# A change to a kernel

A Trainium2 kernel in raw Bass. Each change is traced through the code before it is run; then its result is given, and at the end why.

## The inputs

The reference program's inputs, by name, type and shape:

~~~text
L0_attn_x: float32 [4, 1024, 128]
L0_attn_Wqkv: float32 [128, 384]
L0_attn_Wo: float32 [128, 128]
L0_attn_conv_w: float32 [128, 7]
L0_ffn_gate_W: float32 [128, 8]
L0_ffn_W1: float32 [8, 128, 64]
L0_ffn_b1: float32 [8, 64]
L0_ffn_W2: float32 [8, 64, 128]
L0_ffn_b2: float32 [8, 128]
L0_ffn_Ws1: float32 [128, 64]
L0_ffn_bs1: float32 [64]
L0_ffn_Ws2: float32 [64, 128]
L0_ffn_bs2: float32 [128]
L0_ffn_route_scale: float32 []
~~~

## The kernel

This version passes the check below. Parts that the changes do not touch are left out, as marked.

~~~python
from contextlib import ExitStack
import numpy as np
import concourse.bass as bass
from concourse import mybir
F32 = mybir.dt.float32
BF16 = mybir.dt.bfloat16
ALU = mybir.AluOpType
ACT = mybir.ActivationFunctionType
AX_X = mybir.AxisListType.X
P = 128
HEADS = 8
HD = P // HEADS
TAPS = 7
EXPERTS = 8
HID = 64
T = 1024
NT = T // P
HALF = 512
TPH = HALF // P
EPS = 1e-5
BIG = 3.0e38
PRE = 512
VPRE = 64
LOW = -1
TERMS = [128, 512, 256, 0, 1, 2, 4, 8, 16, 32, 64, LOW]
NM = len(TERMS)
M_LOW = TERMS.index(LOW)
M_128 = TERMS.index(128)
M_TILES = TERMS.index(512)
M_SHIFT = TERMS.index(1)
SHIFTS = TERMS[M_SHIFT:M_LOW]
NV = M_LOW
SLOTS, QUADS = 3, 4
POOL_PRODUCTS = ((1, 0), (1, 1), (2, 0))
TERM_BUFS = 4
CH = 5
N_DMA = 16
N_SHIFT_DMA = 16 * 2 * len(SHIFTS)
N_PSA_FULL, N_PSA_FREE = 16, 14
PSA_V_TOK, PSA_FK_TOK, PSA_SCORES, PSA_SCORES_T, PSA_X, PSA_K, PSA_Q, PSA_V = range(8)
PSA_AHEAD = 2 * 4
N_PRODUCTS = (4, 6, 8)
N_SOFTMAX_STEPS = 5
N_CONV_STEPS = 2 * TAPS - 1
N_FRONT = 3
N_HIDDEN = 4
X3, C4, LOGITS = range(N_FRONT)
N_GATE_STEPS = 24
def upto(b, per_batch, n):
    return b * per_batch + n
def filled(b, use, half):
    return upto(b, N_PSA_FULL, PSA_AHEAD + 2 * use + half + 1)
def psF_fill(u, use):
    return upto(u // 2, 2 * (N_FRONT + N_HIDDEN) + 1, (N_FRONT + N_HIDDEN) * (u % 2) + use)
def freed(b, use, half):
    return upto(b, N_PSA_FREE, PSA_AHEAD + 2 * (use - (use > PSA_SCORES_T)) + half + 1)
class Chain:
    def __init__(self, sem, per_batch):
        self.sem, self.per_batch = sem, per_batch
    def start(self, eng, b):
        self.eng, self.b, self.n = eng, b, 0
    def __call__(self, ins):
        self.n += 1
        ins.then_inc(self.sem, 1)
        self.eng.wait_ge(self.sem, upto(self.b, self.per_batch, self.n))
    def done(self):
        assert self.n == self.per_batch, (self.n, self.per_batch)
def block_kernel(nc, x, Wqkv, Wo, conv_w, gate_W, W1, b1, W2, b2, Ws1, bs1, Ws2, bs2, route_scale, out):
    B = x.shape[0]
    x_tok = x.rearrange("b (j p) c -> b p j c", p=P)
    out_tok = out.rearrange("b (j p) c -> b p j c", p=P)
    with ExitStack() as ctx:
        def sb(name, shape, dt=F32):
            return ctx.enter_context(nc.sbuf_tensor(name, shape, dt))
        def psum(name, shape, dt=F32):
            return ctx.enter_context(nc.psum_tensor(name, shape, dt))
        def sem(name):
            return ctx.enter_context(nc.semaphore(name))
# ... lines 79 to 102 left out
        yc = sb("yc", [P, NT, P])
        x2 = sb("x2", [P, NT, P])
        xn3 = sb("xn3", [P, NT, P])
# ... lines 106 to 111 left out
        ss2, var2, rstd2 = sb("ss2", [P, NT]), sb("var2", [P, NT]), sb("rstd2", [P, NT])
        ss3, var3, rstd3, nmr3 = sb("ss3", [P, NT]), sb("var3", [P, NT]), sb("rstd3", [P, NT]), sb("nmr3", [P, NT])
        ss4, var4, rstd4 = sb("ss4", [P, NT]), sb("var4", [P, NT]), sb("rstd4", [P, NT])
        squares = sb("squares", [P, NT, P])
# ... lines 116 to 128 left out
        qexp, fqT = sb("qexp", [P, T]), sb("fqT", [P, T])
# ... lines 130 to 174 left out
        conv_step, hT_ready, y_ready, yc_ready = sem("conv_step"), sem("hT_ready"), sem("y_ready"), sem("yc_ready")
        ss2_ready, x2_ready, ss3_ready, xn3_ready = sem("ss2_ready"), sem("x2_ready"), sem("ss3_ready"), sem("xn3_ready")
        front_full, front_free = sem("front_full"), sem("front_free")
        hidden_full, hidden_free = sem("hidden_full"), sem("hidden_free")
        gates_turned = sem("gates_turned")
        gate_spread, gated = sem("gate_spread"), sem("gated")
        gate_step, gT_ready, experts_summed = sem("gate_step"), sem("gT_ready"), sem("experts_summed")
        ss4_ready, out_ready = sem("ss4_ready"), sem("out_ready")
        softmax_chain = Chain(softmax_step, N_SOFTMAX_STEPS)
        conv_chain = Chain(conv_step, N_CONV_STEPS)
        def bank(tile):
            return tile // TPH, bass.ts(tile % TPH, P)
        def product(eng, s, q):
            off = TERMS[SLOTS * q + s]
            t0 = HALF if off == 512 else 0
            return eng.tensor_tensor(prods[:, QUADS * (s % 2) + q, t0:T], qT[:, t0:T],
                                     kT[:, PRE - off + t0:PRE - off + T], ALU.mult)
        def front(u, use):
            if u < 2 * B - 2:
                return psF[:, psF_fill(u, use) % 2, :]
            return psY[:] if use == C4 else psH[:]
        def hidden_bank(u, c):
            return psF[:, psF_fill(u, N_FRONT + c) % 2, :]
        def outputs(u):
            if u < 2 * B - 3:
                return psF[:, psF_fill(u, N_FRONT + N_HIDDEN) % 2, :] if u % 2 else psY[:]
            return psA[:, u % 2, :]
        block = ctx.enter_context(nc.Block())
        @block.sync
        def _(sp):
            sp.dma_start(x_in[:], x_tok[0]).then_inc(x_in_ld, 16)
            sp.dma_start(wqkv[:], Wqkv).then_inc(wqkv_ld, 16)
            sp.dma_start(cw[:], conv_w).then_inc(conv_ld, 16)
            sp.dma_start(wo[:], Wo).then_inc(wo_ld, 16)
            sp.dma_start(x_res[:], x_tok[0]).then_inc(x_res_ld, 16)
            sp.wait_ge(w_zeroed, 2)
            sp.dma_start(w1[:, 0:EXPERTS * HID].rearrange("d (e h) -> d e h", e=EXPERTS),
                         W1.rearrange("e d h -> d e h")).then_inc(ffn_ld, 16)
            sp.dma_start(w1[:, 4 * P:4 * P + EXPERTS], gate_W).then_inc(ffn_ld, 16)
            sp.dma_start(w1[:, 4 * P + HID:5 * P], Ws1).then_inc(ffn_ld, 16)
            sp.dma_start(w2[:, 0:4, :], W2.rearrange("(c e) h n -> (e h) c n", e=2)).then_inc(ffn_ld, 16)
            for part in range(3):
                sp.dma_start(w2[8 * part:8 * part + 8, 4, :], b2).then_inc(ffn_ld, 16)
            sp.dma_start(w2[24:25, 4, :], bs2.rearrange("(a n) -> a n", a=1)).then_inc(ffn_ld, 16)
            sp.dma_start(w2[HID:P, 4, :], Ws2).then_inc(ffn_ld, 16)
            sp.dma_start(b1c[:], b1.rearrange("(c e) h -> (e h) c", e=2)).then_inc(ffn_ld, 16)
            sp.dma_start(bs1c[HID:P, :], bs1.rearrange("(h a) -> h a", a=1)).then_inc(ffn_ld, 16)
            sp.dma_start(rscale[:], route_scale.rearrange("(a n) -> a n", a=1).to_broadcast([P, 1])).then_inc(ffn_ld, 16)
            def load_next(b):
                sp.wait_ge(xn_ready, upto(b, NT, NT))
                sp.dma_start(x_in[:], x_tok[b + 1]).then_inc(x_in_ld, 16)
            def load_residual(b):
                sp.wait_ge(x2_ready, upto(b, NT, 0))
                sp.dma_start(x_res[:], x_tok[b]).then_inc(x_res_ld, 16)
            def shift_v(b):
                sp.wait_ge(psA_free, freed(b, PSA_V_TOK, 1))
                for n, off in enumerate(SHIFTS):
                    sp.dma_start(v_shift[off:P, n], v_tok[0:P - off]).then_inc(v_shifted, 16)
                    sp.dma_start(v_shift[0:off, n, 1:NT], v_tok[P - off:P, 0:NT - 1]).then_inc(v_shifted, 16)
            def store(u):
                sp.wait_ge(out_ready, upto(u, TPH, TPH))
                tiles = slice(u % 2 * TPH, (u % 2 + 1) * TPH)
                sp.dma_start(out_tok[u // 2][:, tiles], y_out[:, tiles]).then_inc(out_stored[u % 2], 16)
            for b in range(B + 1):
                if b < B - 1:
                    load_next(b)
                if b < B:
                    shift_v(b)
                if 1 <= b < B:
                    load_residual(b)
                if b:
                    store(2 * b - 2)
                    store(2 * b - 1)
            for half in range(2):
                sp.wait_ge(out_stored[half], upto(B, N_DMA, 0))
        N_FFN_LD = 16 * 12
        @block.gpsimd
        def _(pool):
# ... lines 253 to 297 left out
            def rstd_of(var, src, scale, rstd, step, value, cols):
                nc.gpsimd.tensor_scalar(var[:, cols], src, scale, EPS, ALU.mult, ALU.add).then_inc(step, 1)
                pool.wait_ge(step, value)
                return nc.gpsimd.tensor_tensor(rstd[:, cols], var[:, cols], neg_half[:, cols], ALU.pow)
            def ln1(b):
                pool.wait_ge(stats1, upto(b, 1, 1))
                if b >= 3:
                    pool.wait_ge(ln3_ready, 2 * (b - 2))
                nc.gpsimd.tensor_scalar(neg_mean[:, b % 3, :], mv[:, :, 0], -1.0, 0.0, ALU.mult, ALU.add)
                rstd_of(var1, mv[:, :, 1], 1.0, rstd1, ln1_step, upto(b, 2, 1), slice(0, NT)).then_inc(ln1_step, 1)
                pool.wait_ge(ln1_step, upto(b, 2, 2))
                nc.gpsimd.tensor_tensor(nmr1[:], neg_mean[:, b % 3, :], rstd1[:], ALU.mult).then_inc(ln1_ready, 1)
            def products(b, slots):
                for s in slots:
                    if s == 1:
                        pool.wait_ge(psA_free, freed(b - 1, PSA_Q, 1))
                        pool.wait_ge(y_ready, upto(b, 2, 0))
                    else:
                        pool.wait_ge(group_summed, upto(b, 2, 1))
                    for q in range(QUADS):
                        if (s, q) in POOL_PRODUCTS:
                            product(nc.gpsimd, s, q).then_inc(pool_prod_ready, 1)
            def conv_start(b):
                pool.wait_ge(psA_free, freed(b - 1, PSA_V, 1))
                if b == 0:
                    pool.wait_ge(conv_ld, 16)
                else:
                    pool.wait_ge(hT_ready, upto(b, 2, 0))
                conv_chain.start(pool, b)
                conv_chain(nc.gpsimd.tensor_scalar(convT[:], vT[:, VPRE:VPRE + T], cw[:, TAPS - 1:TAPS], 0.0,
                                                   ALU.mult, ALU.add))
            def conv_taps(b, shifts):
                for shift in shifts:
                    conv_chain(nc.gpsimd.tensor_scalar(tapT[:], vT[:, VPRE - shift:VPRE - shift + T],
                                                       cw[:, TAPS - 1 - shift:TAPS - shift], 0.0,
                                                       ALU.mult, ALU.add))
                    conv_chain(nc.gpsimd.tensor_tensor(convT[:], convT[:], tapT[:], ALU.add))
            def ln2(u):
                pool.wait_ge(ss2_ready, u + 1)
                cols = slice(u % 2 * TPH, (u % 2 + 1) * TPH)
                rstd_of(var2, ss2[:, cols], 1.0 / P, rstd2, ln2_step, u + 1, cols).then_inc(ln2_ready, 1)
            def ln3(u):
                pool.wait_ge(ss3_ready, u + 1)
                cols = slice(u % 2 * TPH, (u % 2 + 1) * TPH)
                rstd_of(var3, ss3[:, cols], 1.0 / P, rstd3, ln3_step, upto(u, 2, 1), cols).then_inc(ln3_step, 1)
                pool.wait_ge(ln3_step, upto(u, 2, 2))
                nc.gpsimd.tensor_tensor(nmr3[:, cols], neg_mean[:, u // 2 % 3, cols], rstd3[:, cols],
                                        ALU.mult).then_inc(ln3_ready, 1)
            def ln4(u):
                pool.wait_ge(ss4_ready, u + 1)
                cols = slice(u % 2 * TPH, (u % 2 + 1) * TPH)
                rstd_of(var4, ss4[:, cols], 1.0 / P, rstd4, ln4_step, u + 1, cols).then_inc(ln4_ready, 1)
# ... lines 350 to 352 left out
            for b in range(B + 1):
                attn, ffn, more = b < B, b >= 1, b < B - 1
                u0, u1 = 2 * b - 2, 2 * b - 1
                if ffn:
                    ln2(u1)
                if attn:
                    products(b, (1,))
                if more:
                    ln1(b + 1)
                if attn:
                    conv_start(b)
                if ffn and attn:
                    ln3(u1)
                if attn:
                    products(b, (2,))
                    conv_taps(b, (1, 2, 3, 4))
                if ffn and attn:
                    ln4(u0)
                if attn:
                    conv_taps(b, (5, 6))
                    conv_chain.done()
                    ln2(2 * b)
                    ln3(2 * b)
                if ffn and attn:
                    ln4(u1)
                if not attn:
                    ln3(u1)
                    ln4(u0)
                    ln4(u1)
        @block.scalar
        def _(act):
            def copy(dst, src):
                return nc.scalar.activation(dst, src, ACT.Copy)
            def evacuate(b, use, half, dst):
                act.wait_ge(psA_full, filled(b, use, half))
                copy(dst, psA[:, half, :]).then_inc(psA_free, 1)
            def normalise1(b):
                act.wait_ge(ln1_ready, upto(b, 1, 1))
                if b:
                    act.wait_ge(xn_kept, upto(b - 1, 1, 1))
                for j in range(NT):
                    nc.scalar.activation(xn[:, j, :], x_in[:, j, :], ACT.Identity, bias=nmr1[:, j:j + 1],
                                         scale=rstd1[:, j:j + 1]).then_inc(xn_ready, 1)
            def keep_normed(b):
                act.wait_ge(yc_ready, upto(b, 2, 0))
                copy(xn_res[:], xn[:]).then_inc(xn_kept, 1)
            def evacuate_x(b):
                for half in range(2):
                    evacuate(b - 1, PSA_X, half, xnT[:, bass.ts(half, HALF)])
            def evacuate_k(b):
                for half in range(2):
                    evacuate(b - 1, PSA_K, half, kT[:, PRE + half * HALF:PRE + (half + 1) * HALF])
            def evacuate_q(b):
                for half in range(2):
                    evacuate(b - 1, PSA_Q, half, qT[:, bass.ts(half, HALF)])
            def evacuate_v(b):
                act.wait_ge(conv_step, upto(b, N_CONV_STEPS, 0))
                for half in range(2):
                    evacuate(b - 1, PSA_V, half, vT[:, VPRE + half * HALF:VPRE + (half + 1) * HALF])
            def features(b):
                act.wait_ge(psA_free, freed(b - 1, PSA_Q, 1))
                nc.scalar.activation(kexp[:], kT[:, PRE:PRE + T], ACT.Exp)
                nc.scalar.activation(fkT[:], kT[:, PRE:PRE + T], ACT.Relu).then_inc(k_feat, 1)
                nc.scalar.activation(qexp[:], qT[:], ACT.Exp)
                act.wait_ge(low_used, b)
                nc.scalar.activation(fqT[:], qT[:], ACT.Relu).then_inc(q_feat, 1)
            def token_major_v(b):
                act.wait_ge(terms_ready, upto(b, NT, 0))
                for half in range(2):
                    evacuate(b, PSA_V_TOK, half, v_tok[:, half * TPH:(half + 1) * TPH, :].rearrange("p j c -> p (j c)"))
            def token_major_fk(b):
                for half in range(2):
                    evacuate(b, PSA_FK_TOK, half, fk_tok[:, half * TPH:(half + 1) * TPH, :].rearrange("p j c -> p (j c)"))
            def scores(b):
                for half in range(2):
                    evacuate(b, PSA_SCORES, half, scoresT[:, bass.ts(half, HALF)])
            def exponentials(b):
                act.wait_ge(logit_ready, upto(b, 1, 1))
                nc.scalar.activation(prob[:], logit[:], ACT.Exp, scale=float(HD) ** -0.5).then_inc(prob_ready, 1)
            def unit_tiles(u):
                return range(u % 2 * TPH, (u % 2 + 1) * TPH)
            def half_cols(u):
                return bass.ts(u % 2, HALF)
            def norm2(u):
                act.wait_ge(yc_ready, u + 1)
                if u >= 2:
                    act.wait_ge(ss4_ready, u - 1)
                for j in unit_tiles(u):
                    last = nc.scalar.activation(squares[:, j, :], yc[:, j, :], ACT.Square, accum_out=ss2[:, j:j + 1])
                last.then_inc(ss2_ready, 1)
            def norm3_squares(u):
                for n, j in enumerate(unit_tiles(u)):
                    act.wait_ge(x2_ready, upto(u, TPH, n + 1))
                    last = nc.scalar.activation(squares[:, j, :], x2[:, j, :], ACT.Square,
                                                bias=neg_mean[:, u // 2 % 3, j:j + 1], accum_out=ss3[:, j:j + 1])
                last.then_inc(ss3_ready, 1)
            def normalise3(u):
                act.wait_ge(ln3_ready, u + 1)
                for j in unit_tiles(u):
                    last = nc.scalar.activation(xn3[:, j, :], x2[:, j, :], ACT.Identity, bias=nmr3[:, j:j + 1],
                                                scale=rstd3[:, j:j + 1])
                last.then_inc(xn3_ready, 1)
            def evacuate_x3(u):
                act.wait_ge(front_full, upto(u, N_FRONT, 1))
                copy(x3T[:, half_cols(u)], front(u, X3)).then_inc(front_free, 1)
            def gate_logits(u):
                act.wait_ge(front_full, upto(u, N_FRONT, 2))
                copy(gate_shared[:, half_cols(u)], front(u, C4)).then_inc(front_free, 1)
                act.wait_ge(front_full, upto(u, N_FRONT, 3))
                if u:
                    act.wait_ge(gate_step, upto(u, N_GATE_STEPS, 0))
                nc.scalar.activation(gexp[:], front(u, LOGITS)[:, 0:TPH * EXPERTS].rearrange("p (j e) -> p j e", e=EXPERTS),
                                     ACT.Exp, scale=-1.0).then_inc(front_free, 1)
            def hidden(u):
                if u == 0:
                    act.wait_ge(ffn_ld, N_FFN_LD)
                nc.scalar.activation(hid[HID:P, 4, half_cols(u)], gate_shared[HID:P, half_cols(u)], ACT.Gelu,
                                     bias=bs1c[HID:P, :])
                for c in range(4):
                    act.wait_ge(hidden_full, upto(u, N_HIDDEN, c + 1))
                    nc.scalar.activation(hid[:, c, half_cols(u)], hidden_bank(u, c), ACT.Gelu,
                                         bias=b1c[:, c:c + 1]).then_inc(hidden_free, 1)
            def gates_expert_major(u):
                act.wait_ge(gates_turned, u + 1)
                parts = psG[0:24, 1, :].bitcast(BF16)[:, 0:HALF]
                copy(gT[:], parts).then_inc(gT_ready, 1)
                copy(hid[0:24, 4, half_cols(u)], parts).then_inc(gT_ready, 1)
            def norm4(u):
                act.wait_ge(experts_summed, u + 1)
                y = outputs(u)
                for n, j in enumerate(unit_tiles(u)):
                    last = nc.scalar.activation(squares[:, j, :], y[:, bass.ts(n, P)], ACT.Square, accum_out=ss4[:, j:j + 1])
                last.then_inc(ss4_ready, 1)
            normalise1(0)
            evacuate_x(0)
            evacuate_k(0)
            evacuate_q(0)
            features(0)
            evacuate_v(0)
            for b in range(B + 1):
                attn, ffn, more = b < B, b >= 1, b < B - 1
                u0, u1 = 2 * b - 2, 2 * b - 1
                if attn:
                    token_major_v(b)
                if ffn:
                    norm2(u1)
                if attn:
# ... lines 500 to 502 left out
                    if ffn:
                        gate_logits(u0)
                    keep_normed(b)
                    if ffn:
                        norm3_squares(u1)
                        hidden(u0)
                    scores(b)
                    if ffn:
                        gates_expert_major(u0)
                    if more:
                        normalise1(b + 1)
                    exponentials(b)
                    if ffn:
                        normalise3(u1)
                        norm4(u0)
                        evacuate_x3(u1)
                        gate_logits(u1)
                    if more:
                        evacuate_x(b + 1)
                    if ffn:
                        hidden(u1)
                    if more:
                        evacuate_k(b + 1)
                        evacuate_q(b + 1)
                    if b == 0:
                        features(b + 1)
                    norm2(2 * b)
                    if ffn:
                        gates_expert_major(u1)
                    if not more:
                        norm3_squares(2 * b)
                        normalise3(2 * b)
                    if more and b:
                        features(b + 1)
                    if more:
                        evacuate_v(b + 1)
                        norm3_squares(2 * b)
                    if ffn:
                        norm4(u1)
                    if more:
                        normalise3(2 * b)
                else:
                    evacuate_x3(u0)
                    norm3_squares(u1)
                    gate_logits(u0)
                    normalise3(u1)
                    evacuate_x3(u1)
                    gate_logits(u1)
                    hidden(u0)
                    gates_expert_major(u0)
                    hidden(u1)
                    gates_expert_major(u1)
                    norm4(u0)
                    norm4(u1)
        @block.vector
        def _(dve):
            nc.vector.memset(w1[:, 4 * P:5 * P], 0.0).then_inc(w_zeroed, 1)
            nc.vector.memset(w2[:, 4, :], 0.0).then_inc(w_zeroed, 1)
            nc.vector.memset(hid[0:32, 4, :], 1.0)
            nc.vector.memset(hid[32:HID, 4, :], 0.0)
            nc.vector.memset(ksum_sel[:], 0.0).then_inc(zeros_set, 1)
            def stats(b):
                dve.wait_ge(x_in_ld, upto(b, N_DMA, 16))
                for j in range(NT):
                    last = nc.vector.bn_stats(bn[:, j, :], x_in[:, j, :])
                last.then_inc(bn_done, 1)
                dve.wait_ge(bn_done, upto(b, 1, 1))
                for j in range(NT):
                    last = nc.vector.bn_aggr(mv[:, j, :], bn[:, j, :])
                last.then_inc(stats1, 1)
            def centre_weights():
                dve.wait_ge(consts_ready, 1)
                nc.vector.tensor_copy(identb[:], ident[:])
                dve.wait_ge(wo_ld, 16)
                nc.vector.tensor_reduce(row_mean[:, 0:1], wo[:], AX_X, ALU.add)
                dve.wait_ge(ffn_ld, N_FFN_LD)
                nc.vector.tensor_reduce(row_mean[:, 1:1 + CH], w2[:], AX_X, ALU.add).then_inc(w_means, 1)
                dve.wait_ge(w_means, 1)
                nc.vector.tensor_scalar(row_mean[:], row_mean[:], 1.0 / P, None, ALU.mult).then_inc(w_means, 1)
                dve.wait_ge(w_means, 2)
                nc.vector.tensor_scalar(wo[:], wo[:], row_mean[:, 0:1], None, ALU.subtract)
                nc.vector.tensor_tensor(w2[:], w2[:], row_mean[:, 1:1 + CH].unsqueeze(2).to_broadcast([P, CH, P]),
                                        ALU.subtract).then_inc(w_centred, 1)
            def key_features(b):
                dve.wait_ge(k_feat, upto(b, 1, 1))
                nc.vector.scalar_tensor_tensor(out=fkT[:], in0=kexp[:], scalar=1.0, in1=fkT[:], op0=ALU.min,
                                               op1=ALU.add, accum_out=ksum[:]).then_inc(fk_ready, 1)
            def query_features(b):
                dve.wait_ge(q_feat, upto(b, 1, 1))
                nc.vector.scalar_tensor_tensor(out=fqT[:], in0=qexp[:], scalar=1.0, in1=fqT[:], op0=ALU.min,
                                               op1=ALU.add).then_inc(fq_ready, 1)
            def products(b, s):
                if s == 0:
                    dve.wait_ge(psA_free, freed(b - 1, PSA_Q, 1))
                if s == 2:
                    dve.wait_ge(group_summed, upto(b, 2, 1))
                for q in range(QUADS):
                    if TERMS[SLOTS * q + s] != LOW and (s, q) not in POOL_PRODUCTS:
                        product(nc.vector, s, q).then_inc(prod_ready, 1)
            def linear_state(b):
                dve.wait_ge(fk_ready, upto(b, 1, 1))
                nc.vector.tensor_scalar(ksum_sel[:, 16:16 + HEADS], head_sel[:], ksum[:], None, ALU.mult)
                dve.wait_ge(kv_summed, upto(b, 1, 1))
                nc.vector.tensor_tensor(kv[:], psY[:, 0:P], head_mask[:], ALU.mult).then_inc(kv_ready, 1)
            def softmax_logits(b):
                dve.wait_ge(psA_full, filled(b, PSA_SCORES_T, 1))
# ... lines 609 to 612 left out
                for half in range(2):
                    ins = nc.vector.tensor_tensor(
                        logit[:, half * TPH:(half + 1) * TPH].rearrange("p j (q s) h -> p (j q) (s h)", s=SLOTS),
                        psA[:, half, :].rearrange("p (r c) -> p r c", c=32)[:, :, 0:SLOTS * HEADS],
                        mask[:, half * TPH:(half + 1) * TPH].rearrange("p j (q s) h -> p (j q) (s h)", s=SLOTS),
                        ALU.add)
                    ins.then_inc(scores_read, 1)
                dve.wait_ge(scores_read, upto(b, 2, 2))
# ... lines 621 to 623 left out
            def softmax_weights(b):
                dve.wait_ge(prob_ready, upto(b, 1, 1))
                softmax_chain(nc.vector.tensor_reduce(den[:], prob[:].rearrange("p j m h -> p j h m"), AX_X, ALU.add))
                softmax_chain(nc.vector.reciprocal(rden[:], den[:]))
                softmax_chain(nc.vector.tensor_tensor(wgt[:], prob[:],
                                                      rden[:].unsqueeze(2).to_broadcast([P, NT, NM, HEADS]),
                                                      ALU.mult))
                softmax_chain(nc.vector.reciprocal(wgt[:, :, M_LOW, :], zden[:]))
            def weigh_low(b):
                dve.wait_ge(low_ready, upto(b, 1, 1))
                w = wgt[:, :, M_LOW, :].unsqueeze(3).to_broadcast([P, NT, HEADS, HD])
                ins = nc.vector.tensor_tensor(low_terms.rearrange("p j (h d) -> p j h d", d=HD),
                                              psG[:].rearrange("p a (j h d) -> p (a j) h d", h=HEADS, d=HD),
                                              w, ALU.mult)
                ins.then_inc(low_used, 1)
            def weigh(b, j):
# ... lines 640 to 644 left out
                def term(m0, m1, src):
                    w = wgt[:, j, m0:m1, :].unsqueeze(3).to_broadcast([P, m1 - m0, HEADS, HD])
                    dst = terms[:, j % TERM_BUFS, m0:m1, :].rearrange("p m (h d) -> p m h d", d=HD)
                    return nc.vector.tensor_tensor(dst, src.rearrange("p m (h d) -> p m h d", d=HD), w, ALU.mult)
                if n > 1:
                    term(M_TILES + 3 - n, M_TILES + 3, v_tok[:, j - 2 * (n - 1):j + 1:2, :])
                else:
                    term(M_TILES + 2, M_TILES + 3, v_tok[:, j:j + 1, :])
                if j >= 1:
                    term(M_128, M_128 + 1, v_tok[:, j - 1:j, :])
                term(M_SHIFT, M_LOW, v_shift[:, :, j, :]).then_inc(terms_ready, 1)
            def add_conv(b, half):
                dve.wait_ge(terms_summed, upto(b, NT, TPH * (half + 1)))
                dve.wait_ge(conv_step, upto(b, N_CONV_STEPS, N_CONV_STEPS))
                cols = bass.ts(half, HALF)
                nc.vector.tensor_tensor(hT[:, cols], psH[:], convT[:, cols], ALU.add).then_inc(hT_ready, 1)
            def add_normed(b, half):
                dve.wait_ge(y_ready, upto(b, 2, half + 1))
                dve.wait_ge(xn_kept, upto(b, 1, 1))
                tiles = slice(half * TPH, (half + 1) * TPH)
                nc.vector.tensor_tensor(yc[:, tiles, :], psY[:].rearrange("p (j c) -> p j c", c=P),
                                        xn_res[:, tiles, :], ALU.add).then_inc(yc_ready, 1)
            def residual(u):
                b, half = u // 2, u % 2
                dve.wait_ge(x_res_ld, upto(b, N_DMA, 16))
                dve.wait_ge(ln2_ready, u + 1)
                if b:
                    dve.wait_ge(out_ready, upto(u - 1, TPH, 0))
                for j in range(half * TPH, (half + 1) * TPH):
                    nc.vector.scalar_tensor_tensor(out=x2[:, j, :], in0=yc[:, j, :], scalar=rstd2[:, j:j + 1],
                                                   in1=x_res[:, j, :], op0=ALU.mult, op1=ALU.add).then_inc(x2_ready, 1)
            def gates(u, steps):
                bc = [P, TPH, EXPERTS]
                den_, sig, score, eq, cand, one1, rest, one2, both, g = (t[:] for t in gtmp)
                m1, c1, m2, c2, msum, mrec = (t[:] for t in gmax)
                tt, ts, red = nc.vector.tensor_tensor, nc.vector.tensor_scalar, nc.vector.tensor_reduce
                rec, copy = nc.vector.reciprocal, nc.vector.tensor_copy
                def spread(t):
                    return t.unsqueeze(2).to_broadcast(bc)
                for n in steps:
                    if n == 0:
                        dve.wait_ge(front_free, upto(u, N_FRONT, 3))
                    if n or u:
                        dve.wait_ge(gate_step, upto(u, N_GATE_STEPS, n))
                    if n == 0:
                        ins = ts(den_, gexp[:], 1.0, None, ALU.add)
                    elif n == 1:
                        ins = rec(sig, den_)
                    elif n == 2:
                        ins = ts(score, sig, rscale[:], None, ALU.mult)
                    elif n == 3:
                        ins = red(m1, score, AX_X, ALU.max)
                    elif n == 4:
                        ins = tt(eq, score, spread(m1), ALU.is_equal)
                    elif n == 5:
                        ins = tt(cand, eq, first_pref[:], ALU.mult)
                    elif n == 6:
                        ins = red(c1, cand, AX_X, ALU.max)
                    elif n == 7:
                        ins = tt(one1, cand, spread(c1), ALU.is_equal)
                    elif n == 8:
                        ins = nc.vector.scalar_tensor_tensor(out=rest, in0=one1, scalar=-BIG, in1=score,
                                                             op0=ALU.mult, op1=ALU.add)
                    elif n == 9:
                        ins = red(m2, rest, AX_X, ALU.max)
                    elif n == 10:
                        ins = tt(eq, rest, spread(m2), ALU.is_equal)
                    elif n == 11:
                        ins = tt(cand, eq, first_pref[:], ALU.mult)
                    elif n == 12:
                        ins = red(c2, cand, AX_X, ALU.max)
                    elif n == 13:
                        ins = tt(one2, cand, spread(c2), ALU.is_equal)
                    elif n == 14:
                        ins = tt(both, one1, one2, ALU.add)
                    elif n == 15:
                        ins = tt(both, both, score, ALU.mult)
                    elif n == 16:
                        ins = tt(msum, m1, m2, ALU.add)
                    elif n == 17:
                        ins = rec(mrec, msum)
                    elif n == 18:
                        ins = tt(g, both, spread(mrec), ALU.mult)
                    elif n == 19:
                        ins = copy(gparts[:, :, 0, :], g)
# ... lines 730 to 733 left out
                    elif n == 22:
                        ins = tt(cand, rest, gparts[:, :, 1, :], ALU.subtract)
                    else:
                        ins = copy(gparts[:, :, 2, :], cand)
                    ins.then_inc(gate_step, 1)
            def gate_hidden(u, chunks):
                cols = bass.ts(u % 2, HALF)
                for c in chunks:
                    dve.wait_ge(gate_spread, upto(u, 4, c + 1))
                    nc.vector.tensor_tensor(hid[:, c, cols], hid[:, c, cols], psG[:, c % 2, :],
                                            ALU.mult).then_inc(gated, 1)
            def finish(u):
                if u >= 2:
                    dve.wait_ge(out_stored[u % 2], upto(u // 2, N_DMA, 0))
                dve.wait_ge(ln4_ready, u + 1)
                for n in range(TPH):
                    j = u % 2 * TPH + n
                    y = outputs(u)[:, bass.ts(n, P)]
                    nc.vector.scalar_tensor_tensor(out=y_out[:, j, :], in0=y, scalar=rstd4[:, j:j + 1],
                                                   in1=x2[:, j, :], op0=ALU.mult, op1=ALU.add).then_inc(out_ready, 1)
            stats(0)
            dve.wait_ge(consts_ready, 1)
            dve.wait_ge(zeros_set, 1)
            for b in range(B + 1):
                attn, ffn, more = b < B, b >= 1, b < B - 1
                u0, u1 = 2 * b - 2, 2 * b - 1
                if attn:
                    products(b, 0)
                    if b == 0:
                        key_features(0)
                    if b >= 2:
                        finish(u0 - 1)
                    if more:
                        stats(b + 1)
                    query_features(b)
# ... lines 769 to 772 left out
                if attn:
# ... lines 774 to 787 left out
                    for j in range(NT):
                        weigh(b, j)
                        if ffn:
                            if j == 3:
                                finish(u0)
                            if 3 <= j <= 5:
                                gates(u1, range(8 * (j - 3), 8 * (j - 2)))
                        if j == TPH:
                            add_conv(b, 0)
                        if j == TPH + 1:
                            add_normed(b, 0)
                    residual(2 * b)
                    if ffn:
                        gate_hidden(u1, range(0, 2))
                    add_conv(b, 1)
                    if ffn:
                        gate_hidden(u1, range(2, 4))
                    if more:
                        key_features(b + 1)
                    add_normed(b, 1)
                    if ffn and not more:
                        finish(u1)
                else:
                    gates(u0, range(0, 24))
                    gate_hidden(u0, range(0, 4))
                    gates(u1, range(0, 24))
                    finish(u0)
                    gate_hidden(u1, range(0, 4))
                    finish(u1)
        @block.tensor
        def _(pe):
            def claim_psA(b, use, half):
                if use == PSA_X:
                    if b >= 0:
                        pe.wait_ge(scores_read, upto(b, 2, half + 1))
                elif use == PSA_V_TOK:
                    pe.wait_ge(psA_free, freed(b - 1, PSA_V, half))
                else:
                    pe.wait_ge(psA_free, freed(b, use - 1, half))
            def turn(b, use, src, later_half=None):
                for j in range(NT):
                    h, cols = bank(j)
                    if j == TPH and later_half:
                        pe.wait_ge(*later_half)
                    if j % TPH == 0:
                        claim_psA(b, use, h)
                    ins = pe.transpose(psA[:, h, cols], src(j), ident[:])
                    if j % TPH == TPH - 1:
                        ins.then_inc(psA_full, 1)
            def project(b, use, part):
                for half in range(2):
                    claim_psA(b, use, half)
                    pe.matmul(psA[:, half, :], wqkv[:, bass.ts(part, P)], xnT[:, bass.ts(half, HALF)],
                              start=True, stop=True).then_inc(psA_full, 1)
            def turn_x(b):
                pe.wait_ge(xn_ready, upto(b, NT, TPH if b == 0 else NT))
                turn(b - 1, PSA_X, lambda j: xn[:, j, :], later_half=(xn_ready, NT) if b == 0 else None)
            def project_k(b):
                project(b - 1, PSA_K, 1)
            def project_q(b):
                project(b - 1, PSA_Q, 0)
            def project_v(b):
                project(b - 1, PSA_V, 2)
            def token_major_v(b):
                turn(b, PSA_V_TOK, lambda j: vT[:, VPRE + j * P:VPRE + (j + 1) * P])
            def token_major_fk(b):
                pe.wait_ge(fk_ready, upto(b, 1, 1))
                turn(b, PSA_FK_TOK, lambda j: fkT[:, bass.ts(j, P)])
            def linear_state(b, first):
                if not first:
                    pe.wait_ge(yc_ready, upto(b, 2, 0))
                pe.wait_ge(psA_free, freed(b, PSA_FK_TOK, 1))
                for j in range(NT):
                    ins = pe.matmul(psY[:, 0:P], fk_tok[:, j, :], v_tok[:, j, :], start=(j == 0), stop=(j == NT - 1))
                ins.then_inc(kv_summed, 1)
# ... lines 863 to 886 left out
            def turn_scores(b):
                turn(b, PSA_SCORES_T, lambda j: scoresT[:, bass.ts(j, P)])
            def low(b):
                if b:
                    pe.wait_ge(gated, upto(b, 8, -4))
                for j in range(NT):
                    h, cols = bank(j)
                    ins = pe.matmul(psG[:, h, cols], fqT[:, bass.ts(j, P)], kv[:], start=True, stop=True)
                ins.then_inc(low_ready, 1)
            def sum_terms(b, j):
                pe.wait_ge(terms_ready, upto(b, NT, j + 1))
                if j % TPH == 0 and (b or j):
                    pe.wait_ge(hT_ready, upto(b, 2, j // TPH))
                dst = psH[:, bass.ts(j % TPH, P)]
                pe.matmul(dst, low_terms[:, j, :], ident[:], is_transpose=True, start=True, stop=False)
                live = [m for m in range(NV) if TERMS[m] < P or TERMS[m] // P <= j]
                for m in live:
                    ins = pe.matmul(dst, terms[:, j % TERM_BUFS, m, :], ident[:], is_transpose=True,
                                    start=False, stop=(m == live[-1]))
                ins.then_inc(terms_summed, 1)
            def output(b, half):
                pe.wait_ge(hT_ready, upto(b, 2, half + 1))
                if half:
                    pe.wait_ge(yc_ready, upto(b, 2, 1))
                elif b:
                    pe.wait_ge(out_ready, upto(2 * b - 1, TPH, 0))
                for j in range(TPH * half, TPH * (half + 1)):
                    ins = pe.matmul(psY[:, bass.ts(j % TPH, P)], hT[:, bass.ts(j, P)], wo[:], start=True, stop=True)
                ins.then_inc(y_ready, 1)
            def unit_tiles(u):
                return range(u % 2 * TPH, (u % 2 + 1) * TPH)
            def half_cols(u):
                return bass.ts(u % 2, HALF)
            def turn_x3(u):
                if u == 2 * B - 2:
                    pe.wait_ge(hT_ready, 2 * B)
                elif u == 2 * B - 1:
                    pe.wait_ge(front_free, upto(u, N_FRONT, 0))
                elif u:
                    pe.wait_ge(hidden_free, upto(u, N_HIDDEN, -(u % 2)))
                pe.wait_ge(xn3_ready, u + 1)
                for n, j in enumerate(unit_tiles(u)):
                    ins = pe.transpose(front(u, X3)[:, bass.ts(n, P)], xn3[:, j, :], ident[:])
                ins.then_inc(front_full, 1)
            def gate_logits(u):
                if u == 2 * B - 2:
                    pe.wait_ge(yc_ready, 2 * B)
                elif u < 2 * B - 2 and u % 2:
                    pe.wait_ge(hidden_free, upto(u, N_HIDDEN, 0))
                elif u < 2 * B - 2 and u:
                    pe.wait_ge(out_ready, upto(u, TPH, 0))
                pe.wait_ge(front_free, upto(u, N_FRONT, 1))
                pe.matmul(front(u, C4), w1[:, 4 * P:5 * P], x3T[:, half_cols(u)], start=True, stop=True).then_inc(front_full, 1)
            def turn_logits(u):
                pe.wait_ge(front_free, upto(u, N_FRONT, 2))
                for n, j in enumerate(unit_tiles(u)):
                    ins = pe.transpose(front(u, LOGITS)[:, bass.ts(n, EXPERTS)], gate_shared[0:EXPERTS, bass.ts(j, P)],
                                       ident[0:EXPERTS, 0:EXPERTS])
                ins.then_inc(front_full, 1)
            def hidden(u, chunks):
                for c in chunks:
                    if c >= 2 or u >= 2 * B - 2:
                        pe.wait_ge(hidden_free, upto(u, N_HIDDEN, c - 1))
                    else:
                        pe.wait_ge(front_free, upto(u, N_FRONT, c + 2))
                    pe.matmul(hidden_bank(u, c), w1[:, bass.ts(c, P)], x3T[:, half_cols(u)],
                              start=True, stop=True).then_inc(hidden_full, 1)
            def gates_expert_major(u, low_of):
                pe.wait_ge(low_used, low_of + 1)
                if u:
                    pe.wait_ge(gated, upto(u, 4, 0))
                pe.wait_ge(gate_step, upto(u, N_GATE_STEPS, N_GATE_STEPS))
                dst = psG[0:24, 1, :].bitcast(BF16)
                for n in range(TPH):
                    ins = pe.transpose(dst[:, bass.ts(n, P)], gparts[:, n].rearrange("p a e -> p (a e)"), identb[:])
                ins.then_inc(gates_turned, 1)
            def spread_gates(u, chunks):
                for c in chunks:
                    if c < 2:
                        pe.wait_ge(gT_ready, upto(u, 2, c + 1))
                    else:
                        pe.wait_ge(gated, upto(u, 4, c - 1))
                    pe.matmul(psG[:, c % 2, :], gate_sel[:, c, :], gT[:], start=True, stop=True).then_inc(gate_spread, 1)
            def experts_out(u):
                if u >= 2 * B - 3:
                    pe.wait_ge(scores_read, 2 * B)
                    if u == 2 * B - 1:
                        pe.wait_ge(out_ready, upto(u - 1, TPH, 0))
                elif u % 2:
                    pe.wait_ge(hidden_free, upto(u, N_HIDDEN, 3))
                else:
                    pe.wait_ge(kv_ready, u // 2 + 2)
                    pe.wait_ge(yc_ready, u + 2)
                dst = outputs(u)
                pe.wait_ge(hidden_free, upto(u, N_HIDDEN, 4))
                pe.wait_ge(gT_ready, upto(u, 2, 2))
                pe.wait_ge(gated, upto(u, 4, 4))
                for n, j in enumerate(unit_tiles(u)):
                    for c in range(CH):
                        ins = pe.matmul(dst[:, bass.ts(n, P)], hid[:, c, bass.ts(j, P)], w2[:, c, :],
                                        start=(c == 0), stop=(c == CH - 1))
                ins.then_inc(experts_summed, 1)
# ... lines 989 to 994 left out
            for b in range(B + 1):
                attn, ffn, more = b < B, b >= 1, b < B - 1
                u0, u1 = 2 * b - 2, 2 * b - 1
                if attn:
# ... lines 999 to 1006 left out
                    if ffn:
                        gate_logits(u0)
                        turn_logits(u0)
                        hidden(u0, range(0, 2))
                    sum_heads(b, 1)
                    if ffn:
                        hidden(u0, range(2, 4))
                    sum_heads(b, 2)
                    turn_scores(b)
                    if ffn:
                        gates_expert_major(u0, b - 1)
                        spread_gates(u0, range(4))
                    low(b)
                    if b == 0:
# ... lines 1021 to 1024 left out
                    if ffn:
                        turn_x3(u1)
                        experts_out(u0)
                        gate_logits(u1)
                    for j in range(NT):
                        if ffn:
                            if j == 1:
                                turn_logits(u1)
                            if j in (2, 4):
                                hidden(u1, range(j - 2, j))
                        if more:
                            if j == 1 and b:
                                turn_x(b + 1)
                            if j == 3 and b:
                                project_k(b + 1)
                            if j == 4 and b:
                                project_q(b + 1)
                            if j == 7:
                                project_v(b + 1)
                        if j == 6 and ffn:
                            gates_expert_major(u1, b)
                        if j == 7 and ffn:
                            spread_gates(u1, range(0, 2))
                        sum_terms(b, j)
                        if j == TPH:
                            output(b, 0)
                    if ffn:
                        spread_gates(u1, range(2, 4))
                    output(b, 1)
                    if ffn:
                        experts_out(u1)
                    if not more:
                        turn_x3(2 * b)
                        gate_logits(2 * b)
                        turn_logits(2 * b)
                        hidden(2 * b, range(0, 2))
                else:
                    turn_x3(u1)
                    gate_logits(u1)
                    turn_logits(u1)
                    gates_expert_major(u0, b - 1)
                    hidden(u0, range(2, 4))
                    spread_gates(u0, range(0, 4))
                    hidden(u1, range(4))
                    experts_out(u0)
                    gates_expert_major(u1, b - 1)
                    spread_gates(u1, range(0, 4))
                    experts_out(u1)
_INS = ['L0_attn_x', 'L0_attn_Wqkv', 'L0_attn_Wo', 'L0_attn_conv_w', 'L0_ffn_gate_W', 'L0_ffn_W1', 'L0_ffn_b1',
        'L0_ffn_W2', 'L0_ffn_b2', 'L0_ffn_Ws1', 'L0_ffn_bs1', 'L0_ffn_Ws2', 'L0_ffn_bs2', 'L0_ffn_route_scale']
def kernel(**inputs):
    import concourse.bacc as bacc
    from concourse.bass_utils import run_bass_kernel_spmd
    nc = bacc.Bacc("TRN2", target_bir_lowering=False, num_devices=1)
    arrays, args = {}, []
    for name in _INS:
        a = np.ascontiguousarray(inputs[name])
        if a.ndim == 0:
            a = a.reshape(1)
        arrays[name] = a
        args.append(nc.dram_tensor(name, a.shape, mybir.dt.from_np(a.dtype), kind="ExternalInput").ap())
    shape = inputs['L0_attn_x'].shape
    args.append(nc.dram_tensor("out", shape, F32, kind="ExternalOutput").ap())
    block_kernel(nc, *args)
    r = run_bass_kernel_spmd(nc, [arrays], core_ids=[0])
    return r.results[0]["out"]
~~~

## The check

Each version is built for the chip and then run in the instruction-level simulator with its race detector on. The run must end, and the outputs must be finite and agree with the reference within bounds. A version can fail by a data race, a semaphore race, a deadlock, NaN or inf, wrong values, a read of memory that it has not written, or a refusal by the build. The simulator fills memory that was never written with NaN and refuses most reads of bytes that still belong to an earlier tile.

## Change 1, to the kernel above

~~~diff
--- before.py
+++ after.py
@@ -189,6 +189,8 @@
             t0 = HALF if off == 512 else 0
             return eng.tensor_tensor(prods[:, QUADS * (s % 2) + q, t0:T], qT[:, t0:T],
                                      kT[:, PRE - off + t0:PRE - off + T], ALU.mult)
+        def x2_of(u):
+            return x2[:] if u < 2 * B - 2 else qexp[:].rearrange("p (j c) -> p j c", c=P)
         def front(u, use):
             if u < 2 * B - 2:
                 return psF[:, psF_fill(u, use) % 2, :]
@@ -373,10 +375,11 @@
                     conv_chain.done()
                     ln2(2 * b)
                     ln3(2 * b)
-                if ffn and attn:
+                if ffn and more:
                     ln4(u1)
                 if not attn:
                     ln3(u1)
+                    ln4(u0 - 1)
                     ln4(u0)
                     ln4(u1)
         @block.scalar
@@ -435,7 +438,7 @@
                 return bass.ts(u % 2, HALF)
             def norm2(u):
                 act.wait_ge(yc_ready, u + 1)
-                if u >= 2:
+                if 2 <= u < 2 * B - 1:
                     act.wait_ge(ss4_ready, u - 1)
                 for j in unit_tiles(u):
                     last = nc.scalar.activation(squares[:, j, :], yc[:, j, :], ACT.Square, accum_out=ss2[:, j:j + 1])
@@ -443,13 +446,13 @@
             def norm3_squares(u):
                 for n, j in enumerate(unit_tiles(u)):
                     act.wait_ge(x2_ready, upto(u, TPH, n + 1))
-                    last = nc.scalar.activation(squares[:, j, :], x2[:, j, :], ACT.Square,
+                    last = nc.scalar.activation(squares[:, j, :], x2_of(u)[:, j, :], ACT.Square,
                                                 bias=neg_mean[:, u // 2 % 3, j:j + 1], accum_out=ss3[:, j:j + 1])
                 last.then_inc(ss3_ready, 1)
             def normalise3(u):
                 act.wait_ge(ln3_ready, u + 1)
                 for j in unit_tiles(u):
-                    last = nc.scalar.activation(xn3[:, j, :], x2[:, j, :], ACT.Identity, bias=nmr3[:, j:j + 1],
+                    last = nc.scalar.activation(xn3[:, j, :], x2_of(u)[:, j, :], ACT.Identity, bias=nmr3[:, j:j + 1],
                                                 scale=rstd3[:, j:j + 1])
                 last.then_inc(xn3_ready, 1)
             def evacuate_x3(u):
@@ -479,6 +482,8 @@
                 copy(hid[0:24, 4, half_cols(u)], parts).then_inc(gT_ready, 1)
             def norm4(u):
                 act.wait_ge(experts_summed, u + 1)
+                if u == 2 * B - 3:
+                    act.wait_ge(ss3_ready, 2 * B)
                 y = outputs(u)
                 for n, j in enumerate(unit_tiles(u)):
                     last = nc.scalar.activation(squares[:, j, :], y[:, bass.ts(n, P)], ACT.Square, accum_out=ss4[:, j:j + 1])
@@ -537,22 +542,22 @@
                     if more:
                         evacuate_v(b + 1)
                         norm3_squares(2 * b)
-                    if ffn:
-                        norm4(u1)
-                    if more:
+                        if ffn:
+                            norm4(u1)
                         normalise3(2 * b)
                 else:
                     evacuate_x3(u0)
+                    gate_logits(u0)
                     norm3_squares(u1)
-                    gate_logits(u0)
+                    hidden(u0)
                     normalise3(u1)
                     evacuate_x3(u1)
+                    gates_expert_major(u0)
                     gate_logits(u1)
-                    hidden(u0)
-                    gates_expert_major(u0)
+                    norm4(u0 - 1)
                     hidden(u1)
+                    norm4(u0)
                     gates_expert_major(u1)
-                    norm4(u0)
                     norm4(u1)
         @block.vector
         def _(dve):
@@ -668,10 +673,10 @@
                 b, half = u // 2, u % 2
                 dve.wait_ge(x_res_ld, upto(b, N_DMA, 16))
                 dve.wait_ge(ln2_ready, u + 1)
-                if b:
+                if 0 < b < B - 1:
                     dve.wait_ge(out_ready, upto(u - 1, TPH, 0))
                 for j in range(half * TPH, (half + 1) * TPH):
-                    nc.vector.scalar_tensor_tensor(out=x2[:, j, :], in0=yc[:, j, :], scalar=rstd2[:, j:j + 1],
+                    nc.vector.scalar_tensor_tensor(out=x2_of(u)[:, j, :], in0=yc[:, j, :], scalar=rstd2[:, j:j + 1],
                                                    in1=x_res[:, j, :], op0=ALU.mult, op1=ALU.add).then_inc(x2_ready, 1)
             def gates(u, steps):
                 bc = [P, TPH, EXPERTS]
@@ -750,7 +755,7 @@
                     j = u % 2 * TPH + n
                     y = outputs(u)[:, bass.ts(n, P)]
                     nc.vector.scalar_tensor_tensor(out=y_out[:, j, :], in0=y, scalar=rstd4[:, j:j + 1],
-                                                   in1=x2[:, j, :], op0=ALU.mult, op1=ALU.add).then_inc(out_ready, 1)
+                                                   in1=x2_of(u)[:, j, :], op0=ALU.mult, op1=ALU.add).then_inc(out_ready, 1)
             stats(0)
             dve.wait_ge(consts_ready, 1)
             dve.wait_ge(zeros_set, 1)
@@ -805,12 +810,11 @@
                     if more:
                         key_features(b + 1)
                     add_normed(b, 1)
-                    if ffn and not more:
-                        finish(u1)
                 else:
                     gates(u0, range(0, 24))
                     gate_hidden(u0, range(0, 4))
                     gates(u1, range(0, 24))
+                    finish(u0 - 1)
                     finish(u0)
                     gate_hidden(u1, range(0, 4))
                     finish(u1)
@@ -1051,21 +1055,21 @@
                     if ffn:
                         spread_gates(u1, range(2, 4))
                     output(b, 1)
-                    if ffn:
+                    if ffn and more:
                         experts_out(u1)
-                    if not more:
-                        turn_x3(2 * b)
-                        gate_logits(2 * b)
-                        turn_logits(2 * b)
-                        hidden(2 * b, range(0, 2))
                 else:
+                    turn_x3(u0)
+                    gate_logits(u0)
+                    turn_logits(u0)
+                    hidden(u0, range(0, 2))
+                    experts_out(u0 - 1)
+                    hidden(u0, range(2, 4))
+                    gates_expert_major(u0, b - 1)
                     turn_x3(u1)
                     gate_logits(u1)
+                    spread_gates(u0, range(0, 4))
                     turn_logits(u1)
-                    gates_expert_major(u0, b - 1)
-                    hidden(u0, range(2, 4))
-                    spread_gates(u0, range(0, 4))
-                    hidden(u1, range(4))
+                    hidden(u1, range(0, 4))
                     experts_out(u0)
                     gates_expert_major(u1, b - 1)
                     spread_gates(u1, range(0, 4))
~~~

### Trace

1. The diff, in order.
 - `x2_of(u)`: `x2` for u < 2B-2, otherwise `qexp` viewed as [P, 8, 128].
 - Pool: `ln4(2B-3)` moves from batch B-1 to the tail, after `ln3(u1)`.
 - `norm2`: unit 2B-1 no longer waits on `ss4_ready`.
 - `norm3_squares`, `normalise3`, `residual`, `finish`: use `x2_of(u)`.
 - `norm4(2B-3)`: gains a wait `ss3_ready >= 2B` and moves to the tail, and the ACT tail is reordered.
 - `residual`: the `out_ready` wait is dropped for b = B-1.
 - DVE: `finish(2B-3)` moves to the tail, after `gates(u1)`.
 - PE: `experts_out(2B-3)` and the front of unit 2B-2 move to the tail, which is reordered.

2. Is the `qexp` view legal and free? It is [P, T] F32 with T = 1024 = 8 x 128, in SBUF, the same shape as `x2`. Its last ACT write is `features(B-1)`, since `features(b+1)` needs `more` for b > 0. `query_features(B-1)` on DVE waits `q_feat` and reads it. `residual(2B-2)` is far later on the same DVE queue. PE's use of `fqT` and the returned `low_ready` lie between them. Units 2B-2 and 2B-1 write different halves.

3. Could a left-out line alias `qexp`? `low_terms` is used as a view. Pool's `products(b, (1,))` waits `y_ready >= 2b`, which ends all `sum_terms` of the previous batch, and that fits a view over `prods`. `features(b+1)` overwrites `qexp` without waiting for the last `sum_terms`, so an alias of `low_terms` on `qexp` would already collide. Lines 79 to 174 are partly hidden; no printed line places another tensor there.

4. Was the dropped `out_ready` wait in `residual` protecting anything else? For u = 2B-2 it was 4(2B-3), meaning `finish(2B-4)` had read `x2` half 0; the write now goes elsewhere. It also ordered `ln4(2B-4)`'s read of `ss4` half 0 before `norm4(2B-2)`. That order remains: PE's `output(B-1, 0)` waits `out_ready >= 4(2B-3)`, and `experts_out(2B-2)` follows it on PE before `experts_summed`. For u = 2B-1 the old wait would need `finish(2B-3)`, now later on DVE and so a self-block; b = B-1 excludes it. `residual(2B-1)` itself is in left-out lines 769-772.

5. Does `norm2(2B-1)` race without the `ss4_ready` wait? It writes `squares` and `ss2` half 1. The earlier writer `norm3_squares(2B-3)` is ordered by `normalise3(2B-3)`'s `ln3_ready` wait. Pool's read of `ss2` in `ln2(2B-3)` precedes `residual(2B-3)`, whose `x2_ready` ACT has awaited. `rstd2` half 1 is rewritten after `ss2_ready = 2B`, which follows `yc_ready = 2B`, a DVE increment after `residual(2B-3)`. All three links hold.

6. The half-1 statistics now have a new order: `norm3_squares(2B-1)`, `norm4(2B-3)`, `norm4(2B-1)`. The first pair is joined by `ss3_ready >= 2B`. For the second, `norm4(2B-1)` awaits `experts_summed = 2B`; PE's `experts_out(2B-1)` waits `out_ready >= 4(2B-2)`, hence `finish(2B-3)`, `ln4(2B-3)` and its `ss4` read. `rstd4` half 1 is safe by the same chain.

7. PSUM outputs. `outputs(2B-3)` is psA bank 1, `outputs(2B-2)` bank 0, `outputs(2B-1)` bank 1. The first two wait `scores_read >= 2B`; the third waits `out_ready` as above, so bank 1 is not overwritten under `norm4` or `finish` of 2B-3. Concurrent work on bank 0 is in another bank.

8. Does `hid` half 1 survive until the delayed `experts_out(2B-3)` has read it? ACT `hidden(2B-1)` rewrites it. In the tail `norm4(u0 - 1)` precedes `hidden(u1)` and waits `experts_summed >= 2B-2`. That closes it, including the Gelu into `hid[HID:P, 4]`. Half 0 was read by `experts_out(2B-4)`, awaited by `norm4(2B-4)` in batch B-1. `x2` half 1 also survives, because 2B-1 goes to `qexp`.

9. psF banks. With p the parity of 15(B-1), unit 2B-2 chunks 0..3 use p+1, p, p+1, p; unit 2B-1 uses p, p+1, p, p+1. Chunk 0 of 2B-1 waits `hidden_free >= 4u-1`, which covers only chunks 0..2 of 2B-2, while its bank was read by chunk 3. Is that open? PE `spread_gates(u0)` still comes before `hidden(u1)` and waits `gT_ready`, incremented by ACT's `gates_expert_major(u0)` after `hidden(u0)`; ACT is FIFO, so chunk 3's read is done. For 2B-2 chunk 0, the previous user is chunk 2 of 2B-3, count 4u-1, exact.

10. psH and psY. `turn_x3(2B-2)` waits `hT_ready >= 2B`, `gate_logits(2B-2)` waits `yc_ready >= 2B`; `turn_x3(2B-1)` waits `front_free >= 3(2B-1)`, all three fronts of 2B-2 released. In psG, `gates_expert_major(u)` waits `gated >= 4u` and `low_used >= B`.

11. Deadlock walk of the tail.
 - PE `turn_x3(u0)` needs `normalise3(2B-2)`, issued in batch B-1 on ACT and fed by `residual`, which no longer waits.
 - ACT `gate_logits(u0)` is fed by PE's next two calls.
 - `experts_out(2B-3)` needs `gated = 4(2B-2)`, from batch B-1.
 - ACT `hidden(u0)` needs PE's four chunks, all before `turn_x3(u1)`.
 - PE `gates_expert_major(u0)` needs DVE `gates(u0)`, which needs `front_free = 3(u0+1)`.
 - ACT `normalise3(u1)` needs Pool `ln3(u1)`, fed by the earlier `norm3_squares(u1)`.
 - `evacuate_x3(u1)` releases PE `gate_logits(u1)`; then ACT `gates_expert_major(u0)` releases `spread_gates(u0)`, whose later chunks need DVE `gate_hidden(u0)`, placed before `gates(u1)`.
 - `turn_logits(u1)` and ACT `gate_logits(u1)` complete each other.

12. The remainder: ACT `norm4(2B-3)` finds both counts reachable; Pool has finished `ln3(u1)` and runs `ln4(2B-3)`; DVE `finish(2B-3)` follows. `hidden(u1)` alternates with PE, `experts_out(u0)` needs `gated = 4(2B-1)`, already given, then `norm4(u0)`. PE `gates_expert_major(u1)` is after `experts_out(u0)`, matching ACT. No cycle appears.

13. Counts. `ln4_step` and `out_ready` still advance in unit order 2B-4, 2B-3, 2B-2, 2B-1. SP's `store(2B-3)` blocks only the last stores. `finish(2B-2)` needs `out_stored[0] = 16(B-1)`, from `store(2B-4)`, issued earlier. Each unit has exactly one `norm4`, `ln4`, `finish` and `experts_out` (B of at least 2 assumed; B comes from the input).

14. Weighing: no fault was found. The riskiest new access is `hidden(2B-1)` over `hid` half 1 beside the delayed `experts_out(2B-3)`, closed by `act.wait_ge(experts_summed, u + 1)` in the preceding `norm4(u0 - 1)`. The residual risk is an unseen second user of `qexp` and the hidden DVE lines. The forecast is a pass.

Verdict before the run: it passes the check (chance of passing: 88 in 100).

### Result

The version passed the check.

## Why change 1 passed

A near version deadlocked:

~~~text
DeadlockException: Deadlock detected!
simulate(): machine quiescent with 50 timeline(s) still parked — deadlock:
  core 0 I-153: parked on SemWait { wait: SyncWait { sync_type: semaphore, id: 166, ant_name: Some("out_ready"), wait_mode: sem_ge_imm, wait_value: Some(24), wait_reg: None }, receive_overhead_ns: 0 }
  core 0 I-1884: parked on SemWait { wait: SyncWait { sync_type: semaphore, id: 118, ant_name: Some("ln2_ready"), wait_mode: sem_ge_imm, wait_value: Some(8), wait_reg: None }, receive_overhead_ns: 7 }
[cut]
~~~

From that version to this one:

~~~diff
--- before.py
+++ after.py
@@ -439,5 +439,5 @@
             def norm2(u):
                 act.wait_ge(yc_ready, u + 1)
-                if u >= 2:
+                if 2 <= u < 2 * B - 1:
                     act.wait_ge(ss4_ready, u - 1)
                 for j in unit_tiles(u):
@@ -483,4 +483,6 @@
             def norm4(u):
                 act.wait_ge(experts_summed, u + 1)
+                if u == 2 * B - 3:
+                    act.wait_ge(ss3_ready, 2 * B)
                 y = outputs(u)
                 for n, j in enumerate(unit_tiles(u)):
~~~

The easiest place to break is ACT's `norm2(2B-1)`, issued at the top of the last trip. `norm4(2B-3)` now stands later on that same queue. The guard `if 2 <= u < 2 * B - 1:` keeps unit 2B-1 from waiting for it.

The near version kept `if u >= 2:`, so that call waited for `ss4_ready` >= 2B-2, a count that only `norm4(2B-3)` supplies. ACT therefore blocked on its own later instruction.

The message fits B = 4. `ln2_ready` >= 8 is `residual(7)` waiting for Pool's `ln2(7)`, which needs the `ss2_ready` that the blocked `norm2(7)` never gives. `out_ready` >= 24 is 4 x 6, the end of `finish(5)`. Likely this is SP's `store(5)`, since the message names no queue. The message cuts off before any ACT wait, so that link comes from the code.

Removing the wait is sound. `norm2(2B-1)` writes `squares` and `ss2`, while the unfinished unit needs `ss4`. Earlier `squares` writes are ordered through `ln3_ready`, and the later `norm4(2B-3)` follows `ss3_ready` >= 2B. That added wait does not break the cycle; `normalise3(u1)`, through `ln3_ready`, already implies it. The deciding rule comes from the code's order and counts: a queue cannot wait on an increment placed after the wait.

On a chip. No chip run of this version is shown, and a pass in the simulator leaves that open.

The trace in hindsight. The forecast was right. Step 5 examined the changed `norm2` guard, but only for a race, and closed it with real waits. Steps 11 and 12 found no cycle, yet did not say that the old count 2B-2 would have blocked ACT before `norm4(2B-3)`; the near run shows this. Recounted: the output, `hid` and psF counts in steps 7 to 9 hold, as do `gated` at 4(2B-1) and `out_stored[0]` at 16(B-1). Step 3 on the `low_terms` alias, and the place of `residual(2B-1)` in step 4, rested on left-out lines; the pass shows only that neither did harm in the simulator, not what those lines say.

To carry over. When a unit's last-trip work is moved later on an engine's queue, find every wait whose count that work supplies, and check that none stands earlier on the same queue. Then check what the removed wait ordered.
